# A change to a kernel

A Trainium2 kernel in raw Bass for eight cores. Each change is traced through the code before it is run; then its result is given, and at the end why.

## The inputs

The reference program's inputs, by name, type and shape, before any split over the cores:

~~~text
x: float32 [32, 64, 256]
ctx_512: float32 [32, 64, 64]
L0_attn_q_w: float32 [256, 256]
L0_attn_q_b: float32 [256]
L0_attn_k_w: float32 [256, 256]
L0_attn_k_b: float32 [256]
L0_attn_v_w: float32 [256, 256]
L0_attn_v_b: float32 [256]
L0_attn_o_w: float32 [256, 256]
L0_attn_o_b: float32 [256]
L0_xattn_q_norm_w: float32 [256]
L0_xattn_k_norm_w: float32 [64]
L0_xattn_w_out: float32 [256, 256]
L0_ffn_Wq: float32 [256, 256]
L0_ffn_Wk: float32 [256, 256]
L0_ffn_Wv: float32 [256, 256]
L0_ffn_Wo: float32 [256, 256]
L0_ffn_w_ln1: float32 [256]
L0_ffn_w_ln2: float32 [256]
L0_ffn_Wr: float32 [8, 256]
L0_ffn_Wg: float32 [8, 512, 256]
L0_ffn_Wu: float32 [8, 512, 256]
L0_ffn_Wd: float32 [8, 256, 512]
L1_attn_w_qkv: float32 [384, 256]
L1_attn_b_qkv: float32 [384]
L1_attn_w_out: float32 [256, 256]
L1_attn_b_out: float32 [256]
L1_xattn_Wq: float32 [2048, 256]
L1_xattn_w_kc_q: float32 [16, 128, 192]
L1_xattn_w_kc_kv: float32 [16, 128, 64]
L1_xattn_W_qr: float32 [16, 192, 64]
L1_xattn_W_kr: float32 [16, 64, 64]
L1_xattn_Wo: float32 [256, 2048]
L1_ffn_weight_up: float32 [1024, 256]
L1_ffn_weight_down: float32 [256, 1024]
L1_ffn_norm_weight: float32 [256]
L1_ffn_gamma: float32 [256]
~~~

## The kernel

This version passes the check below. Parts that the changes do not touch are left out, as marked.

~~~python
from collections import namedtuple
from contextlib import ExitStack
import math
import numpy as np
import concourse.bass as bass
from concourse import mybir
ALU = mybir.AluOpType
ACT = mybir.ActivationFunctionType
AX = mybir.AxisListType
F32 = mybir.dt.float32
BF16 = mybir.dt.bfloat16
F32R = mybir.dt.float32r
U32 = mybir.dt.uint32
CORES = 8
B, S, D = 32 // CORES, 64, 256
DC = 64
P = 128
PAIRS = B // 2
TOK = B * S
KC = D // P
E, I = 8, 512
GT = min(512, TOK)
H1, QC, KV = 16, 192, 64
QH = QC // 2
# ... lines 25 to 51 left out
def shape_tables():
# ... lines 53 to 57 left out
    sin, cos = rope_tables(S, 16, False)
    sign = np.where(np.arange(16) < 8, -1.0, 1.0)
    out["cos16"], out["sin16"] = np.tile(cos, (2, 1)), np.tile(sin * sign, (2, 1))
    out["mask_g4"] = (r[:, None] % 64) // 16 == np.arange(4)
# ... lines 62 to 68 stand in the diff
    out["cos64"], out["sin64"] = np.tile(cos, (2, 1)), np.tile(sin * sign, (2, 1))
    fold = [(0, 0), (1, 0), (1, 1), (2, 1)]
    out["mask_fold"] = np.stack([(t * P + r) // QH == 2 * p + h for t, p in fold for h in range(2)], 1)
# ... lines 72 to 79 left out
    def __init__(self, sem, base=0):
        self.sem, self.base = sem, base
def pipelined(eng, groups, per, stages):
    deepest = max(lag for _, lag in stages)
    for unit in range(groups * per + deepest):
        for stage, lag in stages:
            if 0 <= unit - lag < groups * per:
                stage((unit - lag) // per, (unit - lag) % per)
def wait_done(eng, sem, unit, times=1):
    eng.wait_ge(sem.sem, sem.base + (unit + 1) * times)
def wait_freed(eng, sem, unit, back, times=1):
    if isinstance(unit, int) and unit < back:
        return
    eng.wait_ge(sem.sem, sem.base + (unit + 1 - back) * times)
def least(value, limit):
    return min(value, limit) if isinstance(value, int) else value
def decoder(nc, dram, out):
    with ExitStack() as ctx:
        def sbuf(name, shape, dt=F32):
            return ctx.enter_context(nc.sbuf_tensor(name, shape, dt))
        def signals_of(prefix, names):
            return {n: Signal(ctx.enter_context(nc.semaphore(f"{prefix}_{n}"))) for n in names.split()}
# ... lines 102 to 107 left out
        with nc.sbuf_tensor("XT_r", [P, KC, TOK], F32R) as XT_r:
# ... lines 109 to 111 left out
        with nc.sbuf_tensor("big_r", [P, 16384], F32R) as big_r, nc.sbuf_tensor("mid_r", [P, 12288], F32R) as mid_r:
            with nc.sbuf_tensor("work_r", [P, 9792], F32R) as work_r:
# ... lines 114 to 126 left out
        ps = ctx.enter_context(nc.psum_tensor("ps", [P, 8, 512], F32))
        T, SM = part(tables, TABLES), part(small, SMALL)
# ... lines 129 to 131 left out
        x_parts = big_r[:, 11008:11008 + 2 * KC * TOK].rearrange("p (n k t) -> p n k t", n=2, k=KC)
# ... lines 133 to 139 left out
        kbd = wk.kbd.rearrange("p (b n) -> p b n", b=2)
        vbd = wk.vbd.rearrange("p (b n) -> p b n", b=2)
# ... lines 142 to 146 left out
        xe = wk.xe.rearrange("p (b k t) -> p b k t", b=2, k=KC)
# ... lines 148 to 152 left out
        def stat_cols(slot, j, n=1):
            return stat[:, slot * 64 + j:slot * 64 + j + n]
        def dve_add_residual(L, i, slot, unit, pair, acc, out_ready, acc_times=1):
# ... lines 156 to 182 left out
        def dve_norm_rms(L, unit, slot, to):
            wait_done(nc.vector, L.s.rstd, unit)
            nc.vector.tensor_scalar(to, xn[:, slot].rearrange("p (a c) -> p a c", a=2), stat_cols(slot, 8), stat_cols(slot, 25),
                                    ALU.subtract, ALU.mult).then_inc(L.s.xo.sem, 1)
        def pool_store_x(L, unit, slot, pair):
            wait_done(nc.gpsimd, L.s.y, unit)
            nc.gpsimd.tensor_tensor(X[:, pair, :], X[:, pair, :], xn[:, slot], ALU.add).then_inc(L.s.x_stored.sem, 1)
# ... lines 190 to 193 left out
        def dve_mean_square(L, unit, slot):
            wait_done(nc.vector, L.s.ss, unit)
            nc.vector.tensor_scalar(stat_cols(slot, 13), stat_cols(slot, 12), 1.0 / D, L.rms, ALU.mult,
                                    ALU.add).then_inc(L.s.ms.sem, 1)
        def pool_rms(L, unit, slot):
            wait_done(nc.gpsimd, L.s.ms, unit)
            nc.gpsimd.tensor_tensor(stat_cols(slot, 14), stat_cols(slot, 13), T.negsq, ALU.pow).then_inc(L.s.rr.sem, 1)
# ... lines 201 to 208 stand in the diff
                wait_freed(nc.tensor, L.s.xe, unit, 1)
# ... lines 210 to 243 stand in the diff
        def wait_sublayer(eng, L):
            eng.wait_ge(L.s.x_stored.sem, L.s.x_stored.base + PAIRS)
            if L.transposes:
                wait_done(eng, L.s.xt_stored if L.router else L.s.xe, PAIRS - 1)
# ... lines 248 to 278 left out
        def lin_pe():
# ... lines 280 to 283 left out
            def project(i, k):
# ... lines 285 to 363 left out
        def lin_dve():
# ... lines 365 to 386 left out
            def keep_heads(i, k):
# ... lines 388 to 391 left out
                for b in range(2):
                    ins = dve.tensor_tensor(kvz[:, k, 2 * b:2 * b + 2, :], ps[:, 4 + b, 0:272].rearrange("p (h n) -> p h n", h=2),
                                            mask, ALU.mult)
                ins.then_inc(s.kvz_masked.sem, 1)
            def divide(i, k):
# ... lines 397 to 406 left out
                for h in range(2):
                    rec = lin_rec[:, k, 8 * h:8 * h + 8, None].broadcast_to([P, 8, 16])
                    ins = dve.tensor_tensor(an[:, k, h * P:(h + 1) * P].rearrange("p (n e) -> p n e", n=8),
# ... lines 410 to 426 left out
        def soft(kind, drop, **k):
# ... lines 428 to 435 left out
            if kind == "self0":
                signals["y"] = Signal(soft_sems["own_y"].sem)
# ... lines 438 to 444 stand in the diff
        QUANT = "xw amax gam inv_gam q1 q2 part down own_y"
        def only(names):
            return " ".join(n for n in counted if n not in names.split())
        cross = soft("cross", QUANT + " xn ss ms rr summed k xt_stored x_high qk_psum v_psum xb avT1 routed lg", scale=0.25, rms=1e-5, next_eps=1e-5, xt_scale=SM.ln1, masked=True, v_ahead=None)
# ... lines 449 to 451 left out
        latent = soft("latent", "xn avt x_high rope xq kbd qk_psum v_psum xb ss ms rr xo routed lg xtr xe xt_stored " + QUANT, scale=1.0,
                      next_eps=1e-6, v_ahead=None, transposes=False)
        ffn = soft("ffn", only("xw amax gam inv_gam q1 q2 xo xtr xe scored exped pt0 pt1 ptc0 ptc1 part down o y stats aggr "
                               "eps rstd xn x_stored"), transposes=False)
        qry = named(**signals_of("qry", "q mult add t out"), high=Signal(lin.s.ex.sem, PAIRS), low=Signal(lin.s.qk.sem, PAIRS))
# ... lines 457 to 461 left out
        x_high = sbuf("x_high", [P, KC, TOK], F32R)
        latent_k = sbuf("latent_k", [P, PAIRS, P])
        qts = sbuf("qts", [P, H1 // 2, TOK])
# ... lines 465 to 468 left out
        def score_banks(L, u):
            second = {"cross": ps[:, 5:8:2, :], "self0": ps[:, 6:8, :], "latent": ps[:, 5:8:2, :]}
            return second[L.kind] if u and L.kind in second else ps[:, 0:2, :]
# ... lines 472 to 497 left out
        key_turn = sems("key_turn", "copied cross_psum cross_copied")
# ... lines 499 to 511 left out
        def spread_cross_keys_pool():
            nc.gpsimd.wait_ge(key_turn.cross_copied.sem, 1)
            for p in range(PAIRS):
                dst = kbd[:, p, 0:512].rearrange("p (b g t) -> p b g t", b=2, g=4)
                keys = kT[:, p, 0].rearrange("p (b t) -> p b t", b=2)[:, :, None, :].broadcast_to([P, 2, 4, 64])
                nc.gpsimd.tensor_tensor(dst, keys, T.mask_g4[:, None, :, None].broadcast_to([P, 2, 4, 64]), ALU.mult).then_inc(cross.s.kbd.sem, 1)
        def cross_values_act():
# ... lines 519 to 521 left out
            for p in range(PAIRS):
                for b in range(2):
                    for x in range(2):
                        dst = head_values(cross, p)[64 * x:64 * x + 64, b, :, 16 * x:16 * x + 16]
                        src = ctx_tok[64 * b:64 * b + 64, p, :].rearrange("p (g x d) -> p g x d", g=2, x=2)[:, :, x, :]
                        ins = act.activation(dst, src, ACT.Copy)
# ... lines 528 to 538 left out
        def latent_keys_act():
            nc.scalar.wait_ge(latent.s.qk_t.sem, latent.s.qk_t.base + 1)
            nc.scalar.activation(latent_k[:, :, :], ps[:, 7, 256:512].rearrange("p (b t) -> p b t", b=2), ACT.Copy).then_inc(key_turn.copied.sem, 1)
        def latent_values_act():
            act, s = nc.scalar, latent.s
            act.wait_ge(s.zero.sem, s.zero.base + 1)
            act.wait_ge(fold.kv.sem, 4)
            for p in range(PAIRS):
                for b in range(2):
                    for x in range(2):
                        ins = act.activation(vbd[64 * x:64 * x + 64, p, b * P + 64 * x:b * P + 64 * x + 64],
                                             ctx_tok[64 * b:64 * b + 64, p, :], ACT.Copy)
                ins.then_inc(s.vbd.sem, 1)
        def keep_warm(bank, n):
            for _ in range(n):
                nc.tensor.matmul(ps[:, bank, :], ident_bf[:, :], causal[:, :], start=True, stop=True)
        def soft_pe(L):
            s, pe = L.s, nc.tensor
            def project(i, k):
                u, us, p, slot, a = at(L, i, k)
# ... lines 559 to 564 stand in the diff
                        mm = pe.transpose(ps[:, 6, m * P:(m + 1) * P], xq[:, slot, m * P:(m + 1) * P], T.ident)
# ... lines 566 to 571 stand in the diff
                wq, wkk, nk = (early.f_q, early.f_k, 2) if L.kind == "self0" else (l1a_w.a_q, l1a_w.a_k, 1)
                for w, n, bank, at0 in ((wq, 2, q_bank(L, p), 0), (wkk, nk, k_bank(L, p), 256)):
                    for m in range(n):
                        for kc in range(KC):
# ... lines 576 to 578 left out
            def project_values(i, k):
# ... lines 580 to 585 left out
                wait_freed(pe, s.vbd, p, 1)
                wait_freed(pe, s.xe, p, L.v_ahead + 1)
                if L.router:
                    wait_freed(pe, s.lg, p, L.v_ahead + 2)
                if L.kind == "self1":
                    pe.wait_ge(key_turn.copied.sem, 1)
                for kc in range(KC):
                    mm = pe.matmul(ps[:, 7 if L.kind == "self1" else 5, 256:256 + nv], XT[:, kc, p * P:(p + 1) * P], wv[:, kc * nv:(kc + 1) * nv],
                                   start=kc == 0, stop=kc == 1)
                mm.then_inc(s.v_psum.sem, 1)
# ... lines 596 to 608 stand in the diff
                    for c in range(2):
                        pe.matmul(score_banks(L, u)[:, c, :], ident_bf[:, :], causal[:, :], start=True, stop=True)
                for b in range(2):
                    rb = slice(64 * b, 64 * b + 64)
                    for c in range(2):
                        rc = slice(64 * c, 64 * c + 64)
# ... lines 615 to 624 stand in the diff
                                mm = pe.matmul(score_banks(L, u)[rb, c, a * 256:(a + 1) * 256], qT[rc, slot, a, rb],
                                               kbd[rc, slot, n * 256:(n + 1) * 256], start=False, stop=True,
                                               skip_group_check=True)
                mm.then_inc(s.scored.sem, 1)
            def turn(i, k):
# ... lines 630 to 636 left out
                for half, copied, full in ((0, s.ptc0, s.pt0), (1, s.ptc1, s.pt1)):
                    wait_freed(pe, copied, u, 1)
# ... lines 639 to 659 left out
            def values(i, k):
# ... lines 661 to 667 left out
                for n in range(8):
# ... lines 669 to 672 left out
                    for b in range(2):
                        rb = slice(64 * b, 64 * b + 64)
# ... lines 675 to 677 left out
            def turn_heads(i, k):
                u, us, p, slot, a_unit = at(L, i, k)
                if L.kind != "self1":
                    wait_done(pe, s.subbed, PAIRS - 1)
# ... lines 682 to 689 left out
            def project_out(i, k):
# ... lines 691 to 693 left out
                if L.kind == "latent":
                    if p:
                        wait_freed(pe, s.y, p, 1)
# ... lines 697 to 702 stand in the diff
                    wait_done(pe, s.subbed, PAIRS - 1)
                pairs = {"cross": [(avT[:, us, a], early.x_o, a) for a in range(2)],
# ... lines 705 to 708 left out
                    rhs = o_parts[:, at0[0], at0[1]] if w is None else w[:, at0 * D:(at0 + 1) * D]
                    mm = pe.matmul(ps[:, 7, 0:D], lhs, rhs, start=n == 0, stop=n == len(pairs) - 1)
# ... lines 711 to 718 stand in the diff
            if L.kind == "latent":
                run(pe, L, [(turn, g.turn), (scores, g.scores), (project_out, g.out), (latent_values, g.turn)])
                return
            stages = [(scores, g.scores)] + ([(project, g.project)] if L.kind == "self1" else []) + ([(project_values, g.values_in)] if L.kind != "cross" else [])
            stages += [(turn, g.turn)] + (fold_stage(fold_pe, 0) if L.kind == "self1" else []) + [(turn_heads, g.out)]
            stages += [(values, g.turn), (project_out, g.out)]
            stages += [(turn_x, g.turn_x)] + (fold_stage(fold_pe, 1) if L.kind == "self1" else [(project, g.project)])
            run(pe, L, stages)
        def soft_act(L):
# ... lines 728 to 735 stand in the diff
                    return
                wait_done(act, s.qk_t if L.kind == "cross" else s.qk_psum, p)
                wait_freed(act, s.scored, p, 2, L.upp)
                if L.kind in ("cross", "self0"):
                    act.activation(qT[:, slot], ps[:, q_bank(L, p), 0:256].rearrange("p (a t) -> p a t", a=2),
                                   ACT.Copy).then_inc(s.q.sem, 1)
                else:
                    for m in range(2):
                        ins = act.activation(qT[:, slot, m], ps[:, 6, m * P:(m + 1) * P], ACT.Identity, bias=SM.l1_qb[:, m:m + 1])
                    ins.then_inc(s.q.sem, 1)
                    wait_freed(act, s.kbd, p, 2)
                    act.activation(kT[:, slot, 0], ps[:, 6, 256:384], ACT.Identity, bias=SM.l1_kb).then_inc(s.k.sem, 1)
            def spread_v(i, k):
# ... lines 749 to 755 left out
                for b in range(2):
                    rb = slice(64 * b, 64 * b + 64)
                    for x in range(2):
                        rx = slice(64 * x, 64 * x + 64)
                        dst = head_values(L, slot)[rx, b, :, 16 * x:16 * x + 16].rearrange("p (c a g) d -> p c a g d", c=2, a=2)
                        src = ps[rb, 5, 256:512].rearrange("p (a c g x d) -> p a c g x d", a=2, c=2, g=2, x=2)
                        for c in range(2):
                            ins = act.activation(dst[:, c], src[:, :, c, :, x, :], ACT.Copy)
# ... lines 764 to 779 left out
            def copy_av(i, k):
                u, us, p, slot, a = at(L, i, k)
                if L.kind == "latent":
                    wait_freed(act, s.o, p, 1)
                    act.wait_ge(s.av.sem, s.av.base + 2 * u + 1)
                    act.activation(c_parts[:, 0, 0:4], ps[:, 4, :].rearrange("p (n t) -> p n t", n=4), ACT.Copy).then_inc(s.avT.sem, 1)
                    wait_done(act, s.av, u, 2)
                    act.activation(c_parts[:, 0, 4:8], ps[:, 6, :].rearrange("p (n t) -> p n t", n=4), ACT.Copy).then_inc(s.avT1.sem, 1)
# ... lines 788 to 794 left out
                act.activation(avT[:, us, 0:wide // P], ps[:, bank, 0:wide].rearrange("p (a t) -> p a t", t=P), ACT.Copy).then_inc(s.avT.sem, 1)
# ... lines 796 to 800 left out
            stages += [(copy_pt, g.turn)] + (fold_stage(fold_act, 0) if L.kind == "self1" else [])
            stages += [(copy_av, g.out)] if L.kind != "latent" else []
            stages += [(square, g.out + 1)] if not L.norm else []
# ... lines 804 to 821 stand in the diff
        def soft_dve(L):
            s, dve = L.s, nc.vector
            def bank(u):
                return score_banks(L, u).rearrange("p c (n t) -> p c n t", t=64)
            def top(i, k):
                u, us, p, slot, a = at(L, i, k)
                wait_done(dve, s.scored, u)
                dve.tensor_reduce(scores_max[:, us].rearrange("p (c n) -> p c n", c=2), bank(u), AX.X, ALU.max).then_inc(s.maxed.sem, 1)
            def below_top(i, k):
# ... lines 831 to 833 left out
                dve.tensor_tensor(sd[:, us].rearrange("p (c n t) -> p c n t", c=2, t=64), bank(u),
                                  scores_max[:, us].rearrange("p (c n) -> p c n", c=2)[:, :, :, None].broadcast_to([P, 2, 8, 64]), ALU.subtract).then_inc(s.subbed.sem, 1)
            def inverse_sum(i, k):
                u, us, p, slot, a = at(L, i, k)
                wait_done(dve, s.exped, u)
                dve.tensor_reduce(scores_sum[:, us], sd[:, us].rearrange("p (n t) -> p n t", t=64), AX.X,
                                  ALU.add).then_inc(s.summed.sem, 1)
# ... lines 841 to 846 left out
            def divide_heads(i, k):
# ... lines 848 to 855 left out
                dst = head_out[:, us, 0:16 * d].rearrange("p (m x d) -> p m x d", x=2, d=d)
                dve.tensor_tensor(dst, out_heads[:, :, 0:2 * d].rearrange("p m (x d) -> p m x d", x=2),
                                  inv[:, :, :, None].broadcast_to([P, 8, 2, d]), ALU.mult).then_inc(s.normed.sem, 1)
            def rotate_q(i, k):
# ... lines 860 to 872 left out
                for m in range(2):
                    ins = dve.tensor_tensor(xq[:, slot, m * P:(m + 1) * P].rearrange("p (c g d) -> p c g d", c=2, g=4),
                                            by_tile(xr)[:, m], by_tile(part2)[:, m], ALU.add)
                ins.then_inc(s.xq.sem, 1)
            def spread_k(i, k):
# ... lines 878 to 880 left out
                for m in range(2):
                    dst = kbd[:, slot, m * 512:(m + 1) * 512].rearrange("p (b g t) -> p b g t", b=2, g=4)
# ... lines 883 to 888 stand in the diff
                wait_freed(dve, s.av, u, 1, 2 if L.kind == "latent" else 1)
                dve.tensor_copy(pT[:, 4:8], ps[:, 3, :].rearrange("p (n t) -> p n t", n=4)).then_inc(s.ptc1.sem, 1)
            def spread_v(i, k):
# ... lines 892 to 897 left out
                for b in range(2):
                    rb = slice(64 * b, 64 * b + 64)
                    for x in range(2):
                        rx = slice(64 * x, 64 * x + 64)
                        dst = head_values(L, slot)[rx, b, :, 8 * x:8 * x + 8]
                        src = ps[rb, 7, 256:320].rearrange("p (g x d) -> p g x d", g=4, x=2)[:, :, x, :]
                        bias = SM.l1_vb[rb].rearrange("p (g x d) -> p g x d", g=4, x=2)[:, :, x, :]
                        ins = dve.tensor_tensor(dst, src, bias, ALU.add)
                ins.then_inc(s.vbd.sem, 1)
            def post(step):
                def stage(i, k):
                    u, us, p, slot, a = at(L, i, k)
                    if a == L.upp - 1:
                        step(p, slot)
                return stage
            def add(p, slot):
# ... lines 914 to 949 left out
        def soft_pool(L):
            s, pool = L.s, nc.gpsimd
            if L.kind in ("self0", "self1"):
# ... lines 953 to 958 stand in the diff
                split_low(pool, moe.w_low_pool, 1, 2)
            def load(i, k):
# ... lines 961 to 963 left out
                if L.bias_x:
                    pool.tensor_tensor(X[:, p, :], X[:, p, :], SM.l1_ob, ALU.add).then_inc(s.xb.sem, 1)
            def spread_k(i, k):
# ... lines 967 to 970 left out
                wait_freed(pool, s.scored, p, 2, L.upp)
                heads, mask = (8, T.mask_g8) if L.kind == "self1" else (4, T.mask_g4)
                for m in range(2 if L.kind == "self0" else 1):
                    n = 2 * heads * 64
                    dst = kbd[:, slot, m * n:(m + 1) * n].rearrange("p (b g t) -> p b g t", b=2, g=heads)
                    keys = kT[:, slot, m].rearrange("p (b t) -> p b t", b=2)[:, :, None, :].broadcast_to([P, 2, heads, 64])
                    ins = pool.tensor_tensor(dst, keys, mask[:, None, :, None].broadcast_to([P, 2, heads, 64]), ALU.mult)
                ins.then_inc(s.kbd.sem, 1)
            def post(step):
                def stage(i, k):
                    u, us, p, slot, a = at(L, i, k)
                    if a == L.upp - 1:
                        step(p, slot)
                return stage
            g = L.lags
            stages = [(load, g.scores)] if L.bias_x else []
            if not L.norm:
                stages += [(post(lambda p, slot: pool_rms(L, p, slot)), g.out + 1)]
# ... lines 989 to 995 stand in the diff
            run(pool, L, stages)
        def cross_keys_dve():
# ... lines 998 to 1003 left out
            def step(ins):
                n[0] += 1
                ins.then_inc(s.dve_keys.sem, 1)
# ... lines 1007 to 1010 left out
            dve.tensor_scalar(ss, ss, 1.0 / DC, 1e-5, ALU.mult, ALU.add).then_inc(s.key_ms.sem, 1)
# ... lines 1012 to 1032 left out
        moe = sems("moe", "top idx gap ex one p1 p2 idxf hot hot1 hot2 cw cwe gu silu h h_high h_low w_high w_low w_low_pool down acc")
# ... lines 1034 to 1201 left out
        def split_high_act(e, n):
            nc.scalar.wait_ge((ld.expert0, ld.expert1)[e % 2].sem, 16 * (e // 2) + 16)
            nc.scalar.activation(piece_of(w_parts[e % 2][:, 0], n), piece_of(raw[e % 2], n), ACT.Copy).then_inc(moe.w_high.sem, 1)
        def split_low(eng, done, e, n):
            eng.wait_ge(moe.w_high.sem, PIECES * e + n + 1)
            eng.tensor_tensor(piece_of(w_parts[e % 2][:, 1], n), piece_of(raw[e % 2], n),
                              piece_of(w_parts[e % 2][:, 0], n).bitcast(F32), ALU.subtract).then_inc(done.sem, 1)
# ... lines 1209 to 1224 left out
        norm = named(stats=Signal(moe.top.sem, PAIRS), aggr=Signal(moe.idx.sem, PAIRS), eps=Signal(moe.gap.sem, 1),
                     rstd=Signal(moe.ex.sem, 1), x=Signal(lin.s.an.sem, PAIRS), xtr=Signal(lin.s.atr.sem, PAIRS),
                     xe=Signal(lin.s.anT.sem, PAIRS))
# ... lines 1228 to 1230 left out
        def norm_dve():
# ... lines 1232 to 1238 left out
            dve.tensor_scalar(norm_rstd, norm_moments[:, :, 1], LN_EPS, None, ALU.add).then_inc(norm.eps.sem, 1)
            dve.wait_ge(norm.rstd.sem, norm.rstd.base + 1)
            for p in range(PAIRS):
                dve.tensor_scalar(X[:, p, :], X[:, p, :], norm_moments[:, p, 0:1], norm_rstd[:, p:p + 1], ALU.subtract,
                                  ALU.mult).then_inc(norm.x.sem, 1)
        def norm_pool():
# ... lines 1245 to 1250 stand in the diff
                    for kc in range(KC):
                        at0 = kc * 2 * P + q * P
                        mm = nc.tensor.transpose(ps[:, n, at0:at0 + P], X[:, 2 * n + q, kc * P:(kc + 1) * P], T.ident)
                mm.then_inc(norm.xtr.sem, 1)
        def norm_act():
            for n in range(PAIRS // 2):
                nc.scalar.wait_ge(norm.xtr.sem, norm.xtr.base + n + 1)
                nc.scalar.activation(XT[:, :, 2 * n * P:2 * (n + 1) * P], ps[:, n, :].rearrange("p (k t) -> p k t", k=KC),
                                     ACT.Copy).then_inc(norm.xe.sem, 1)
        fold = named(**signals_of("fold", "psum act dve kv"), low=Signal(lin.s.low.sem, PAIRS),
                     x_high=Signal(lin.s.kb.sem, PAIRS), x_low=Signal(lin.s.vb.sem, PAIRS))
# ... lines 1262 to 1270 left out
        def fold_stage(do, place):
# ... lines 1272 to 1275 left out
            for lag in range(0, len(FOLD_TURNS), 2 * PAIRS):
                def stage(i, k, lag=lag):
                    turn = lag + 2 * PAIRS * i + k
# ... lines 1279 to 1327 left out
        def fold_dve(n):
# ... lines 1329 to 1335 left out
            else:
                parts, full = fold_places(n)
                dve.wait_ge(fold.act.sem, n + 1)
                dve.tensor_tensor(parts[1], full, parts[0].bitcast(F32), ALU.subtract).then_inc(fold.dve.sem, 1)
        def fold_low_pool(n):
            kind, at0 = steps[n]
            if kind == "s":
                nc.gpsimd.wait_ge(fold.act.sem, n + 1)
                nc.gpsimd.tensor_tensor(fold_s[1][:, at0 // 2, at0 % 2], fold_s_full[:, at0 // 2, at0 % 2],
                                        fold_s[0][:, at0 // 2, at0 % 2].bitcast(F32), ALU.subtract).then_inc(fold.low.sem, 1)
        def rotate_kv_dve():
            dve = nc.vector
            t1 = mid[:, 2048:2048 + PAIRS * KV].rearrange("p (t n) -> p t n", t=PAIRS)
            t2 = mid[:, 3072:3072 + PAIRS * KV].rearrange("p (t n) -> p t n", t=PAIRS)
            dve.tensor_tensor(t1, ctx_tok[:, :, :], T.cos64[:, None, :].broadcast_to([P, PAIRS, KV]), ALU.mult).then_inc(fold.kv.sem, 1)
            for x in range(2):
                dst, src = slice(32 * x, 32 * x + 32), slice(32 - 32 * x, 64 - 32 * x)
                dve.tensor_tensor(t2[:, :, dst], ctx_tok[:, :, src], T.sin64[:, None, dst].broadcast_to([P, PAIRS, 32]),
                                  ALU.mult).then_inc(fold.kv.sem, 1)
            dve.wait_ge(fold.kv.sem, 3)
            dve.tensor_tensor(ctx_tok[:, :, :], t1, t2, ALU.add).then_inc(fold.kv.sem, 1)
# ... lines 1357 to 1367 stand in the diff
                for t in range(3):
                    j = 3 * u + t
                    wait_freed(pe, qry.mult, j, 3)
                    for x in range(2):
                        for y, (a, b) in enumerate(PRODUCTS):
                            for kc in range(KC):
                                at0 = x * H1 * QH + (3 * k + t) * P
                                mm = pe.matmul(ps[:, 2 * t + x, 0:GT], fold_q[:, a, kc, at0:at0 + P],
                                               (x_high, XT_r)[b][:, kc, bass.ds(i * GT, GT)], start=y + kc == 0, stop=y + kc == 3)
# ... lines 1377 to 1386 stand in the diff
                        for y, (a, b) in enumerate(PRODUCTS):
                            mm = pe.matmul(ps[:, 6 + pair, 0:GT], fold_s[a][:, k, x, m], rotated[k % 2][:, b, t, x], start=n + y == 0,
                                           stop=n + y == 5)
                    mm.then_inc(qry.t.sem, 1)
            pipelined(pe, TOK // GT, 4, [(make, 0), (to_keys, 1)])
        def wait_rotated_freed(eng, u, t):
            if u >= 2:
                eng.wait_ge(qry.t.sem, 2 * (u - 1) - (1 if t == 0 else 0))
        def query_dve():
            dve = nc.vector
            def low(j):
                u, t = j // 3, j % 3
                wait_rotated_freed(dve, u, t)
                wait_done(dve, qry.high, j)
                dve.tensor_tensor(rotated[u % 2][:, 1, t], turned[:, t, 0::2], rotated[u % 2][:, 0, t].bitcast(F32), ALU.subtract).then_inc(qry.low.sem, 1)
            steps_of_query = 4 * (TOK // GT) * 3
            for j in range(steps_of_query + 2):
                if j < steps_of_query:
                    k, t = j // 3 % 4, j % 3
                    wait_done(dve, qry.q, j)
                    wait_freed(dve, qry.low, j, 3)
                    halves_in = ps[:, 2 * t:2 * t + 2, 0:GT].rearrange("p x (b s) -> p x b s", s=S)
                    for n in range(2):
                        table = rope_q[:, 2 * n:2 * n + 2, t, None, :].broadcast_to([P, 2, GT // S, S])
                        ins = dve.tensor_tensor(turned[:, t, 2 * n:2 * n + 2].rearrange("p x (b s) -> p x b s", s=S), halves_in, table, ALU.mult)
                    ins.then_inc(qry.mult.sem, 1)
                if j >= 2:
                    low(j - 2)
        def query_pool():
            pool = nc.gpsimd
            def combine(i, k):
                u = 4 * i + k
                for t in range(3):
# ... lines 1420 to 1443 stand in the diff
        up_q = sbuf("up_q", [P, KC * HID], BF16)[:, :]
        down_q = sbuf("down_q", [P, HID // P * D], F32R)[:, :]
# ... lines 1446 to 1448 left out
        def ternary_sum_act(n):
            nc.scalar.wait_ge(ld.ffn.sem, 16)
            nc.scalar.activation((up_q, down_q)[n], (fw.up, fw.down)[n], ACT.Abs, accum_out=tst[:, n:n + 1]).then_inc(tern.sums.sem, 1)
# ... lines 1452 to 1622 left out
            sp.dma_start(big[:, 12288:], dram["latent"][:, 12288:]).then_inc(ld.latent_q.sem, 16)
            wait_parts(sp, E - 2)
            sp.dma_start(big[:, 4096:7168], dram["latent"][:, 4096:7168]).then_inc(ld.latent_kq.sem, 16)
            sp.wait_ge(moe.down.sem, PAIRS * E)
            sp.dma_start(big[:, 7168:12288], dram["latent"][:, 7168:12288]).then_inc(ld.latent_o.sem, 16)
            sp.dma_start(big[:, 0:4096], dram["latent"][:, 0:4096]).then_inc(ld.latent_s.sem, 16)
# ... lines 1629 to 1634 left out
        def _(pool):
# ... lines 1636 to 1648 left out
            pool.wait_ge(norm.xe.sem, norm.xe.base + PAIRS // 2)
            soft_pool(grouped)
            wait_sublayer(pool, grouped)
            pool.memset(wk.vbd, 0.0).then_inc(latent.s.zero.sem, 1)
# ... lines 1653 to 1656 left out
        def _(pe):
            lin_pe()
            pe.wait_ge(ld.early.sem, 16)
            pe.wait_ge(setup.causal.sem, 1)
            pe.wait_ge(setup.ident.sem, 1)
# ... lines 1662 to 1677 stand in the diff
        def _(act):
            lin_act()
            soft_act(cross)
# ... lines 1681 to 1690 left out
        @block.vector
        def _(dve):
# ... lines 1693 to 1702 stand in the diff
            moe_dve()
            dve.wait_ge(moe.acc.sem, PAIRS * E)
            norm_dve()
            dve.wait_ge(norm.xe.sem, norm.xe.base + PAIRS // 2)
# ... lines 1707 to 1743 left out
    latent = {"wq": i["L1_xattn_Wq"].reshape(H1, P, D).transpose(1, 0, 2), "wkcq": i["L1_xattn_w_kc_q"].transpose(1, 0, 2),
              "wqr": top64(wqr), "wkr": top64(i["L1_xattn_W_kr"].transpose(2, 0, 1).reshape(KV, -1)),
              "wkckv": i["L1_xattn_w_kc_kv"].transpose(1, 0, 2), "wo": halves(i["L1_xattn_Wo"].T)}
# ... lines 1747 to 1754 left out
    own = slice(core * B, (core + 1) * B)
# ... lines 1756 to 1770 left out
~~~

## The check

Each version is built for the chip and then run in the instruction-level simulator with its race detector on. The run must end, and the outputs must be finite and agree with the reference within bounds. A version can fail by a data race, a semaphore race, a deadlock, NaN or inf, wrong values, a read of memory that it has not written, or a refusal by the build. The simulator fills memory that was never written with NaN and refuses most reads of bytes that still belong to an earlier tile.

## Change 1, to the kernel above

~~~diff
--- before.py
+++ after.py
@@ -62,7 +62,7 @@
     out["mask_g8"] = (r[:, None] % 64) // 8 == np.arange(8)
     sin, cos = rope_tables(S, QC, True)
     rows = (np.arange(3)[None, :] * P + r[:, None]) % QH
-    kinds = [cos[:, :QH], sin[:, :QH], sin[:, QH:], cos[:, QH:]]
+    kinds = [cos[:, :QH], -sin[:, :QH], sin[:, QH:], cos[:, QH:]]
     out["rope_q"] = np.stack([k.T[rows] for k in kinds], 1).reshape(P, -1)
     sin, cos = rope_tables(S, KV, True)
     sign = np.where(np.arange(KV) < KV // 2, -1.0, 1.0)
@@ -201,8 +201,8 @@
         def dve_scale_rms(L, unit, slot):
             wait_done(nc.vector, L.s.rr, unit)
             nc.vector.tensor_scalar(xo[:, slot], xn[:, slot], stat_cols(slot, 14), None, ALU.mult).then_inc(L.s.xo.sem, 1)
-        def xt_bank(L, p):
-            return {"cross": 2, "self0": (5, 3)[p], "self1": 6}[L.kind]
+        def xt_bank(L, p, kc):
+            return (4, (3, 5)[kc])[p] if L.kind == "self0" else 2 if L.kind == "cross" else p
         def pe_transpose_x(L, unit, slot):
             wait_done(nc.tensor, L.s.xo if L.rms else L.s.x_stored, unit)
             if not L.router:
@@ -210,34 +210,37 @@
             if L.v_ahead is not None:
                 nc.tensor.wait_ge(L.s.vbd.sem, L.s.vbd.base + least(unit + 1 + L.v_ahead, PAIRS))
             if L.kind == "self1":
-                wait_freed(nc.tensor, fold.x_low, unit, 1)
+                wait_done(nc.tensor, L.s.subbed, 2 * PAIRS - 1)
             src = xo[:, slot] if L.rms else X[:, unit, :]
             for kc in range(KC):
-                mm = nc.tensor.transpose(ps[:, xt_bank(L, unit), kc * P:(kc + 1) * P], src[:, kc * P:(kc + 1) * P], T.ident)
+                mm = nc.tensor.transpose(ps[:, xt_bank(L, unit, kc), kc * P:(kc + 1) * P], src[:, kc * P:(kc + 1) * P], T.ident)
             mm.then_inc(L.s.xtr.sem, 1)
         def act_copy_xt(L, unit, slot):
             wait_done(nc.scalar, L.s.xtr, unit)
             for kc in range(KC):
                 scale = L.xt_scale[:, kc:kc + 1] if L.xt_scale is not None else 1.0
                 dst = x_parts[:, 0, kc, unit * P:(unit + 1) * P] if L.router else x_high[:, kc, unit * P:(unit + 1) * P] if L.kind == "self1" else XT[:, kc, bass.ds(unit * P, P)]
-                a = nc.scalar.activation(dst, ps[:, xt_bank(L, unit), kc * P:(kc + 1) * P], ACT.Copy, scale=scale)
-            a.then_inc((L.s.x_high if L.router else L.s.xe).sem, 1)
+                a = nc.scalar.activation(dst, ps[:, xt_bank(L, unit, kc), kc * P:(kc + 1) * P], ACT.Copy, scale=scale)
+                if L.router:
+                    a.then_inc(L.s.x_high.sem, 1)
+            if not L.router:
+                a.then_inc(L.s.xe.sem, 1)
         def act_copy_router_xt(L, unit):
             wait_done(nc.scalar, L.s.xt_stored, unit)
             for kc in range(KC):
-                a = nc.scalar.activation(xe[:, unit, kc, :], ps[:, xt_bank(L, unit), kc * P:(kc + 1) * P], ACT.Copy,
+                a = nc.scalar.activation(xe[:, unit, kc, :], ps[:, xt_bank(L, unit, kc), kc * P:(kc + 1) * P], ACT.Copy,
                                          scale=L.xt_scale[:, kc:kc + 1])
             a.then_inc(L.s.xe.sem, 1)
         def dve_low_x(L, unit, slot):
             wait_done(nc.vector, L.s.xe, unit)
             own = slice(unit * P, (unit + 1) * P)
-            nc.vector.tensor_tensor(XT_r[:, :, own], ps[:, 6, 0:KC * P].rearrange("p (k t) -> p k t", k=KC),
+            nc.vector.tensor_tensor(XT_r[:, :, own], ps[:, unit, 0:KC * P].rearrange("p (k t) -> p k t", k=KC),
                                     x_high[:, :, own].bitcast(F32), ALU.subtract).then_inc(fold.x_low.sem, 1)
         def dve_store_low_xt(L, unit):
-            wait_done(nc.vector, L.s.x_high, unit)
             for kc in range(KC):
+                nc.vector.wait_ge(L.s.x_high.sem, L.s.x_high.base + KC * unit + kc + 1)
                 own = slice(unit * P, (unit + 1) * P)
-                ins = nc.vector.scalar_tensor_tensor(out=x_parts[:, 1, kc, own], in0=ps[:, xt_bank(L, unit), kc * P:(kc + 1) * P],
+                ins = nc.vector.scalar_tensor_tensor(out=x_parts[:, 1, kc, own], in0=ps[:, xt_bank(L, unit, kc), kc * P:(kc + 1) * P],
                                                      scalar=L.xt_scale[:, kc:kc + 1], in1=x_parts[:, 0, kc, own].bitcast(F32),
                                                      op0=ALU.mult, op1=ALU.subtract)
             ins.then_inc(L.s.xt_stored.sem, 1)
@@ -438,7 +441,7 @@
             project = 1 if kind == "cross" else 0
             n = project + (1 if kind == "latent" else 2)
             turn = n + (2 if kind == "latent" else 1)
-            turn_x = turn + 3
+            turn_x = turn + (2 if kind == "self1" else 3)
             lags = named(project=project, scores=n, values_in=n, turn=turn, out=turn + 1, turn_x=turn_x, route=turn_x + 1)
             return named(**{**dict(lags=lags, kind=kind, upp=1, bias_x=False, norm=True, rms=None, transposes=True, router=False,
                                    xt_scale=None, v_ahead=3, masked=False, twice=False, next_eps=None, s=named(**signals)), **k})
@@ -559,6 +562,7 @@
                 if a:
                     return
                 if L.kind == "cross":
+                    keep_warm(5, 2 if p else 18)
                     wait_done(pe, s.xq, p)
                     wait_freed(pe, s.q, p, 1)
                     for m in range(2):
@@ -566,6 +570,9 @@
                     mm.then_inc(s.qk_t.sem, 1)
                     return
                 if L.kind == "self0":
+                    if p == PAIRS - 1:
+                        keep_warm(2, 2)
+                        pe_transpose_x(cross, p, slot)
                     wait_done(pe, cross.s.xe, p)
                 else:
                     wait_freed(pe, s.k, p, 1)
@@ -596,13 +603,18 @@
             def scores(i, k):
                 u, us, p, slot, a_unit = at(L, i, k)
                 if L.kind == "latent":
-                    pe.wait_ge(qry.out.sem, 8)
-                    pe.wait_ge(key_turn.copied.sem, 1)
-                else:
-                    wait_done(pe, s.q, p)
-                    wait_done(pe, s.kbd, p)
-                    if L.kind == "self1":
-                        wait_freed(pe, s.subbed, u, 1)
+                    if p == 0:
+                        for copied, heads in ((6, (4, 5)), (7, (6,)), (8, (7,))):
+                            pe.wait_ge(qry.out.sem, copied)
+                            mm = latent_scores_pe(p, heads)
+                    else:
+                        mm = latent_scores_pe(p, range(8))
+                    mm.then_inc(s.scored.sem, 1)
+                    return
+                wait_done(pe, s.q, p)
+                wait_done(pe, s.kbd, p)
+                if L.kind == "self1":
+                    wait_freed(pe, s.subbed, u, 1)
                 if not L.masked:
                     pe.matmul(score_banks(L, u)[:, 0, 0:2], ident_bf[:, :], ident_bf[:, 0:2], start=True, stop=True)
                 if L.masked:
@@ -615,10 +627,6 @@
                         if L.kind == "self1":
                             mm = pe.matmul(ps[rb, c, :], qT[rc, slot, a_unit, rb], kbd[rc, slot, b * 512:(b + 1) * 512],
                                            start=True, stop=True)
-                        elif L.kind == "latent":
-                            for h in range(8):
-                                mm = pe.matmul(score_banks(L, p)[rb, c, h * 64:(h + 1) * 64], qts[rc, h, p * P + 64 * b:p * P + 64 * b + 64],
-                                               latent_k[rc, p, rb], start=True, stop=True)
                         else:
                             for a in range(2):
                                 n = b if L.kind == "cross" else 2 * a + b
@@ -697,6 +705,8 @@
                         keep_warm(7, 6)
                     wait_done(pe, c_low, u, 2)
                 else:
+                    if L.kind == "self1" and p == PAIRS - 1:
+                        keep_warm(3, 6)
                     wait_done(pe, s.avT, u)
                 wait_freed(pe, s.y, p, 1)
                 if L.kind != "self1":
@@ -711,8 +721,14 @@
                 mm.then_inc(s.o.sem, 1)
             def turn_x(i, k):
                 u, us, p, slot, a = at(L, i, k)
+                if L.kind == "cross":
+                    if p == PAIRS - 1:
+                        return
+                    keep_warm(3, 3)
                 if L.kind == "self0":
                     keep_warm(2, 3)
+                if L.kind == "self1" and p == PAIRS - 1:
+                    keep_warm(3, 11)
                 if a == L.upp - 1:
                     pe_transpose_x(L, p, slot)
             g = L.lags
@@ -728,8 +744,21 @@
             s, act = L.s, nc.scalar
             def copy_xt(i, k):
                 u, us, p, slot, a = at(L, i, k)
+                if L.kind == "cross" and p == PAIRS - 1:
+                    return
                 if a == L.upp - 1:
                     act_copy_xt(L, p, slot)
+            def split_ahead(i, k):
+                if k == 0:
+                    split_high_act(0, 2)
+                    split_high_act(1, 0)
+                else:
+                    act.wait_ge(fold.kv.sem, 4)
+                    split_high_act(1, 1)
+                    split_high_act(1, 2)
+            def copy_last_xt(i, k):
+                if k == 0:
+                    act_copy_xt(cross, PAIRS - 1, PAIRS - 1)
             def copy_qkv(i, k):
                 u, us, p, slot, a = at(L, i, k)
                 if a:
@@ -804,18 +833,15 @@
             stages += [(copy_xt, g.turn_x)] if L.transposes else []
             stages += [(copy_router_xt, g.turn_x + 2)] if L.router else []
             if L.kind == "self0":
-                stages += [(lambda i, k: k or split_high_act(1, 2), g.out)]
+                stages += [(lambda i, k: k or ternary_sum_act(1), g.out)]
             if L.kind == "cross":
                 stages += [(lambda i, k: k or ternary_sum_act(0), g.scores), (lambda i, k: k or split_high_act(0, 0), g.scores),
                            (lambda i, k: k and split_high_act(0, 1), g.out)]
             stages += [(exponent, g.scores)]
-            if L.kind == "self0":
-                stages += [(lambda i, k: k or ternary_sum_act(1), g.project)]
-            if L.kind == "self0":
-                stages += [(lambda i, k: k and split_high_act(1, 1), g.scores)]
             stages += [(copy_av, g.turn)] if L.kind == "latent" else [(copy_qkv, g.project)] if L.kind != "self1" else []
             if L.kind == "self0":
-                stages += [(lambda i, k: k and split_high_act(0, 2), g.project), (lambda i, k: k and split_high_act(1, 0), g.project)]
+                stages += [(copy_last_xt, g.project)]
+                stages += [(split_ahead, g.project)]
             if L.kind == "self1":
                 stages = [(copy_qkv, g.project)] + stages
             run(act, L, stages + (fold_stage(fold_act, 1) if L.kind == "self1" else []))
@@ -883,6 +909,10 @@
                     keys = ps[:, k_bank(L, p), 256 + m * P:256 + (m + 1) * P].rearrange("p (b t) -> p b t", b=2)[:, :, None, :]
                     ins = dve.tensor_tensor(dst, keys.broadcast_to([P, 2, 4, 64]), mask, ALU.mult)
                 ins.then_inc(s.kbd.sem, 1)
+                if p == 0:
+                    dve.wait_ge(cross.s.vbd.sem, PAIRS)
+                    rotate_kv_dve()
+                    split_low(dve, moe.w_low, 0, 0)
             def copy_pt(i, k):
                 u, us, p, slot, a = at(L, i, k)
                 wait_done(dve, s.pt1, u)
@@ -953,6 +983,8 @@
                 clear_values_pool(L)
             if L.kind == "self0":
                 pool.wait_ge(fold.kv.sem, 4)
+                pool.wait_ge(moe.w_low.sem, 1)
+                split_low(pool, moe.w_low, 0, 1)
                 split_low(pool, moe.w_low_pool, 0, 2)
                 split_low(pool, moe.w_low_pool, 1, 0)
                 split_low(pool, moe.w_low, 1, 1)
@@ -989,7 +1021,7 @@
             if L.norm:
                 stages += [(post(lambda p, slot: pool_rstd(L, p, slot)), g.out)]
             if L.kind == "self0":
-                stages += [(post(lambda p, slot: pool_store_x(L, p, slot, p)), g.out)]
+                stages += [(post(lambda p, slot: pool_store_x(L, p, slot, p)), g.out + 2)]
             stages += [(spread_k, g.project)] if L.kind == "self1" else []
             if L.kind == "self1":
                 stages += fold_stage(fold_low_pool, 0) + fold_stage(fold_low_pool, 1)
@@ -1245,6 +1277,7 @@
             nc.gpsimd.wait_ge(norm.eps.sem, norm.eps.base + 1)
             nc.gpsimd.tensor_tensor(norm_rstd, norm_rstd, T.negsq.broadcast_to([P, PAIRS]), ALU.pow).then_inc(norm.rstd.sem, 1)
         def norm_pe():
+            keep_warm(1, 12)
             for n in range(PAIRS // 2):
                 for q in range(2):
                     nc.tensor.wait_ge(norm.x.sem, norm.x.base + 2 * n + q + 1)
@@ -1357,11 +1390,22 @@
         turned = work[:, 0:12 * GT].rearrange("p (b n t) -> p b n t", b=3, n=4)
         rotated = [t.rearrange("p (a n x t) -> p a n x t", a=2, n=3, x=2) for t in (big_r[:, 0:12 * GT], work_r[:, 4672:4672 + 12 * GT])]
         rope_q = T.rope_q.rearrange("p (n t s) -> p n t s", n=4, t=3)
+        def latent_scores_pe(p, heads):
+            banks = score_banks(latent, p)
+            for b in range(2):
+                rb = slice(64 * b, 64 * b + 64)
+                for c in range(2):
+                    rc = slice(64 * c, 64 * c + 64)
+                    for h in heads:
+                        mm = nc.tensor.matmul(banks[rb, c, h * 64:(h + 1) * 64], qts[rc, h, p * P + 64 * b:p * P + 64 * b + 64],
+                                              latent_k[rc, p, rb], start=True, stop=True)
+            return mm
         def query_pe():
             pe = nc.tensor
             def make(i, k):
                 u = 4 * i + k
                 if k == 0:
+                    keep_warm(5, 4)
                     pe.wait_ge(fold.act.sem, H1)
                     pe.wait_ge(fold.dve.sem, H1)
                     pe.wait_ge(fold.x_low.sem, fold.x_low.base + PAIRS)
@@ -1377,10 +1421,16 @@
                     mm.then_inc(qry.q.sem, 1)
             def to_keys(i, k):
                 u = 4 * i + k
-                wait_freed(pe, qry.out, u, 1, 2)
+                if k == 3:
+                    pe.wait_ge(qry.out.sem, 4)
+                    pe.wait_ge(qry.mult.sem, 3 * u + 1)
+                    pe.wait_ge(key_turn.copied.sem, 1)
+                    latent_scores_pe(0, range(4))
                 pe.wait_ge(fold.act.sem, H1 + 8 + 2 * k + 2)
                 pe.wait_ge(fold.low.sem, fold.low.base + 2 * k + 2)
                 for pair in range(2):
+                    if u:
+                        pe.wait_ge(qry.out.sem, 2 * (u - 1) + pair + 1)
                     pe.wait_ge(qry.low.sem, qry.low.base + 3 * u + 2 + pair)
                     terms = [(x, m, t) for m, (t, q) in enumerate(TILE_PAIRS) if q == pair for x in range(2)]
                     for n, (x, m, t) in enumerate(terms):
@@ -1420,24 +1470,27 @@
                     j = 3 * u + t
                     b = t
                     wait_done(pool, qry.mult, j)
-                    pool.tensor_tensor(turned[:, b, 0], turned[:, b, 0], turned[:, b, 1], ALU.subtract)
-                    pool.tensor_tensor(turned[:, b, 2], turned[:, b, 2], turned[:, b, 3], ALU.add).then_inc(qry.add.sem, 1)
+                    pool.tensor_tensor(turned[:, b, 0::2], turned[:, b, 0::2], turned[:, b, 1::2], ALU.add).then_inc(qry.add.sem, 1)
             pipelined(pool, TOK // GT, 4, [(combine, 0)])
         def query_act():
             act = nc.scalar
-            def high(i, k):
-                u = 4 * i + k
-                for t in range(3):
-                    b = t
-                    wait_rotated_freed(act, u, t)
-                    wait_done(act, qry.add, 3 * u + t)
-                    act.activation(rotated[u % 2][:, 0, t], turned[:, b, 0::2], ACT.Copy).then_inc(qry.high.sem, 1)
-            def copy(i, k):
-                u = 4 * i + k
-                for pair in range(2):
-                    wait_done(act, qry.t, 2 * u + pair)
-                    act.activation(qts[:, 2 * k + pair], ps[:, 6 + pair, 0:GT], ACT.Copy).then_inc(qry.out.sem, 1)
-            pipelined(act, TOK // GT, 4, [(high, 0), (copy, 1)])
+            def high(u, t):
+                wait_rotated_freed(act, u, t)
+                wait_done(act, qry.add, 3 * u + t)
+                act.activation(rotated[u % 2][:, 0, t], turned[:, t, 0::2], ACT.Copy).then_inc(qry.high.sem, 1)
+            def copy(u, pair):
+                wait_done(act, qry.t, 2 * u + pair)
+                act.activation(qts[:, 2 * u + pair], ps[:, 6 + pair, 0:GT], ACT.Copy).then_inc(qry.out.sem, 1)
+            for u in range(4):
+                high(u, 0)
+                high(u, 1)
+                if u:
+                    copy(u - 1, 0)
+                high(u, 2)
+                if u:
+                    copy(u - 1, 1)
+            for pair in range(2):
+                copy(3, pair)
         tern = sems("tern", "sums total mean inv scaled up down gs")
         ffn_raw = big[:, 12288:16384]
         fw = part(ffn_raw, FFN)
@@ -1662,16 +1715,17 @@
             soft_pe(cross)
             soft_pe(causal_self)
             ternary_total_pe()
+            keep_warm(1, 4)
             wait_done(pe, causal_self.s.xt_stored, PAIRS - 1)
             moe_pe()
             pe.wait_ge(moe.acc.sem, PAIRS * E)
             norm_pe()
             latent_keys_pe()
+            keep_warm(1, 2)
             pe.wait_ge(norm.xe.sem, norm.xe.base + PAIRS // 2)
             pe.wait_ge(ld.l1a.sem, 80)
             soft_pe(grouped)
             query_pe()
-            pe.wait_ge(qry.out.sem, TOK // GT * 8)
             soft_pe(latent)
             ffn_pe()
         @block.scalar
@@ -1693,10 +1747,6 @@
             cross_keys_dve()
             lin_dve()
             soft_dve(cross)
-            dve.wait_ge(cross.s.vbd.sem, PAIRS)
-            rotate_kv_dve()
-            for n in range(2):
-                split_low(dve, moe.w_low, 0, n)
             soft_dve(causal_self)
             ternary_mean_dve()
             wait_sublayer(dve, causal_self)
~~~

### Trace

1. Hunks in order.
 - `rope_q`: one of four tables negated.
 - `xt_bank` gains `kc`: self0 uses bank 4 (p=0) and banks 3, 5 (p=1); self1 uses bank p.
 - Self1 transposes wait `subbed` instead of `fold.x_low`; `x_high` counts per `kc`.
 - Self1 `turn_x` lag drops by one.
 - `keep_warm` added on banks 5, 2, 3 and 1.
 - Cross's last transpose moves into self0's `project`, its ACT copy into `copy_last_xt`.
 - Latent scores split by heads.
 - ACT weight splits and `ternary_sum_act(1)` move.
 - `rotate_kv_dve` and one low split move into `spread_k`; the other goes to Pool.
 - Pool's `pool_store_x` moves to `g.out + 2`.
 - Query: per-pair waits, one Pool add, new ACT order, removed `qry.out` wait.

2. Rope. `turned` planes 0..3 hold x0·cos, x1·(-sin), x0·sin', x1·cos'. The old code subtracted plane 1 from plane 0. `turned[:, b, 0::2] + turned[:, b, 1::2]` adds 0+1 and 2+3, with the sign in the table. Values are equal, Pool touches SBUF only, and `qry.add` still rises once per j.

3. Sizes: B=4, PAIRS=2, TOK=GT=256, KC=2. Self1 has upp=2, so four units, with scores lag 2, turn 3, out 4, turn_x 5. Does `wait_done(subbed, 3)` deadlock? The p=0 transpose is unit 1 at trip 6; scores of unit 3 were issued at trip 5. `project_out` unit 1 ran at trip 5, ahead of the `x_stored` wait. The visible order has no cycle; the fold stages' DVE waits are left out. All scores are read before banks 0 and 1 are overwritten. Separate banks per p make the old `x_low` wait needless, and `query_pe` waits `fold.x_low` to PAIRS before reusing banks 0 and 1.

4. `x_high`: ACT adds one per kc, so 4 in all. DVE waits base+1, +2, +3, +4, which match. Other soft kinds drop or do not use this name in the printed lines; self1's list is left out.

5. Can ACT and DVE now read one bank together? For p=1, ACT's kc=1 reads bank 5 while DVE's kc=0 reads bank 3: disjoint. For p=0 both kc are bank 4. ACT signals after kc=0 and goes on to read columns 128:256 while `dve_store_low_xt` may read columns 0:128. The Trainium skill's PSUM page says that two engines reading one bank and quadrant collide, reads included. No semaphore orders these two reads; whether they meet depends on DVE arriving during ACT's short second read. At p=0 DVE still has pair 1's residual and norm work in its queue around trips 5 to 7. The order of those stages is left out, so this stays a possible collision, not a certain one. They are not a write-read pair, so no wrong order of data follows.

6. Moved cross transpose. PE self0 trip 0: `project(0)` waits `cross.xe` 1. Trip 1: `keep_warm(2, 2)` overwrites bank 2; is pair 0's copy finished? The trip 0 wait on `cross.s.xe` closes that. Then transposes wait `xo` 2 (DVE's cross work) and signal `xtr` 2. ACT trip 0: `copy_qkv(0)` waits PE's trip 0, then `copy_last_xt` waits `xtr` 2, which PE issues at trip 1 without needing later ACT work. PE next waits `cross.xe` 2. No cycle. DVE goes straight from `soft_dve(cross)` to `soft_dve(causal_self)`.

7. Weight splits. ACT order is (0,0),(0,1),(0,2),(1,0),(1,1),(1,2), matching `PIECES * e + n + 1`. (1,1) used to follow `exponent(0)`, hence DVE's rotation; it now waits `fold.kv` 4. That comes from `spread_k(0)`, which needs PE's `project(0)` and `cross.vbd` 2, so ACT is not waiting on itself. `w_low`: DVE adds 1 for (0,0); Pool waits `w_low` 1, then adds for (0,1) and later (1,1). The increments are ordered. Placement of `raw` and `w_parts` is left out.

8. `pool_store_x` at lag 6: Pool does rms(0), rms(1), store(0). rms(1) needs `project_out(1)` at trip 5, before PE's `turn_x(0)` at trip 6. `project_out(1)` waits y(0), which does not need store(0). Closed. Self0 p=0 transposes into bank 4 at trip 6, after `avT` of unit 1 was waited on, so the earlier head stages are past.

9. `keep_warm`. Cross bank 5 at trips 1 and 2 precedes cross scores of unit 1 (trip 4) in banks 5 and 7. The setup waits for `causal` and identity come earlier on PE. Self1 bank 3: at trip 6 `values(3)` precedes `project_out(2)`; it consumes `pT[:, 4:8]`, whose copy is from bank 3, though its wait is left out. Bank 1 in `norm_pe` follows `moe.acc` PAIRS·E. Bank 5 in `make` stands before the fold waits; the fold banks are left out, as is the bank of `ternary_total_pe` beside `keep_warm(1, 4)`.

10. Query order. PE trip u: make(u), then to_keys(u-1). ACT: high(u,0), high(u,1), copy(u-1,0), high(u,2), copy(u-1,1). Could copy(u-1,0) before high(u,2) block? It needs low(3u-2), done in DVE step 3u after mult(3u); that needs q(3u) from make(u) and high(u-1,1), already issued. make(u) t=2 needs mult(3u-1), which needs low(3u-4), also past. Pair 1 needs low(3u-1), hence high(u-1,2), past. For u=3, high(3,0) waits t≥3, from to_keys(1) pair 0. The tail works: copy(3,0) and copy(3,1) follow t=7, 8. Closed.

11. Early latent scores. At k=3, u=3: `out` ≥ 4 gives heads 0..3 and `mult` ≥ 10 is j=9, the last read of banks 0 and 1. `copied` ≥ 1 gives `latent_k`. `to_keys` pairs wait `out` 5 and 6, freeing banks 6 and 7 one at a time. In `scores(0)`, `out` 6, 7 and 8 release heads 4,5, then 6, then 7. Each matmul has start=True on its own columns: the flag clears bits, not data, per the skill's PSUM page, so earlier heads survive. `scored` rises once per pair. For p=1, banks 5 and 7: `out` 8 implies mult j=11 and the last bank 7 copy, so the removed wait is replaced.

12. Weighing. Counts, deadlock paths and formulas close where printed. The only printed weakness is bank 4 at self0 p=0, where an ACT read and a DVE read have no order; it fails only if they meet in time. Moved weight destinations and several warm-up banks rest on left-out lines. The riskiest new access with a full closing line is the early latent score write to banks 0 and 1, closed by `pe.wait_ge(qry.mult.sem, 3 * u + 1)`. The forecast is a pass, with the bank conflict as the main alternative.

Verdict before the run: it passes the check (chance of passing: 66 in 100).

### Result

The version failed with a data race.

~~~text
PsumBankConflict: PSUM bank conflict (core 0): DVE READ(ps) and the earlier Activation READ(ps) both use PSUM bank 4, partitions 0-31, and nothing orders them: the earlier instruction is Activation instruction #66 and engine DVE is only synchronized with Activation instructions through #65.
Prior Instruction I-2393 : ACT Activation out=[dt.float32r@big_r_set+11264:[[16384, 128], [1, 128]]] in=[dt.float32@ps_set+2176:[[4096, 128], [1, 128]], 0, dt.float32@small_set+1093:[[1929, 128], [1, 1]], 0] func=ActivationFunctionType.Copy  update:S[soft_x_high]++1
Current Instruction I-3044 : DVE TensorScalarPtr wait:S[soft_x_high]>=1 out=[dt.float32r@big_r_set+11520:[[16384, 128], [1, 128]]] in=[dt.float32@ps_set+2048:[[4096, 128], [1, 128]], dt.float32@small_set+1092:[[1929, 128], [1, 1]], dt.float32@big_r_set+11008:[[16384, 128], [1, 128]]] op0=AluOpType.mult reverse0=False op1=AluOpType.subtract reverse1=False apply_transpose=False is_tensor_scalar_addr=False is_scalar_tensor_tensor=True is_tensor_tensor_scan=False negate_second_output=False 
~~~

## Trying a fix

Step 5 found it. Activation #66's `ps_set+2176` is bank 4, `kc=1`; DVE's `ps_set+2048` is `kc=0`, released by `soft_x_high>=1`. A repair must count both copies wherever both `kc` share a bank; pair 1's banks 3 and 5 may keep the finer wait.

~~~diff
--- before.py
+++ after.py
@@ -239,5 +239,6 @@
         def dve_store_low_xt(L, unit):
             for kc in range(KC):
-                nc.vector.wait_ge(L.s.x_high.sem, L.s.x_high.base + KC * unit + kc + 1)
+                copied = KC if xt_bank(L, unit, 0) == xt_bank(L, unit, KC - 1) else kc + 1
+                nc.vector.wait_ge(L.s.x_high.sem, L.s.x_high.base + KC * unit + copied)
                 own = slice(unit * P, (unit + 1) * P)
                 ins = nc.vector.scalar_tensor_tensor(out=x_parts[:, 1, kc, own], in0=ps[:, xt_bank(L, unit, kc), kc * P:(kc + 1) * P],
~~~

For pair 0 DVE now waits for `x_high` 2, after both ACT reads of bank 4; the router copy already waits for `xt_stored`. Pair 1 still waits for 3 and 4. Totals are unchanged, and both ACT copies need only `xtr`, so no cycle arises. The risk left is a second fault that this one hid, in the moved weight splits, the warm-up banks or the early latent scores, where some lines are left out. Chance of passing: 77 in 100.

The patched version passed the check.

The pass confirms that ordering pair 0's reads removes the reported conflict. The patch cures it: ACT's second read of bank 4 now comes before DVE's first. It gives up, for pair 0, the chance of DVE's first half running beside that read. Pair 1 keeps the finer wait, and the rest of the change stays. The pass covers the simulator only; the patched version was not run on a chip.

## Why change 1 failed

The rule that decides the case is on the Trainium skill's PSUM page: two engines may not access one bank and quadrant together, reads against reads and disjoint columns included. Before the change, one `x_high` increment followed both ACT copies, so DVE's single wait covered the whole bank.

On a chip, an overlap in time would raise `PSUM_COLLISION` and mostly return wrong data to the readers. Whether the two reads would in fact meet in time was not measured.

The trace in hindsight. Step 5 found the exact pair and the skill rule, then excused it: "this stays a possible collision, not a certain one". Step 12 rested on the same ground, that it "fails only if they meet in time". That timing test was never held against the check itself, which includes a race detector and asks for an order, not for an overlap. The printed wait for the first count does not cover ACT's second read. Most of DVE's residual and norm stages are left out, so it is the message that shows that nothing else orders the two: DVE is synchronized with Activation instructions only through #65, and the second read is #66.

Step 12 then ranked an unordered pair below a pass. Step 5's phrase "no wrong order of data follows" is also a weak defence: the PSUM page says that colliding reads mostly return wrong data. The patched version passes with this one wait changed, so no second fault of the change showed in the check.

To carry over. When a completion signal is split into finer counts so that a second engine may start sooner, check for each count that the first engine's remaining accesses fall in another PSUM bank or quadrant, or are ordered against the second engine's in some other way. An unordered pair of reads by two engines in one bank and quadrant is itself the fault, whatever the likely timing.
